# A change to a kernel

A Trainium2 kernel in raw Bass. Each change is traced through the code before it is run; then its result is given, and at the end why.

## The inputs

From the reference program:

~~~python
kernel_name = 'mk_gnn_preln_d4_gnn_r16_56ef97'
~~~

The reference program's inputs, by name, type and shape:

~~~text
x: float32 [3125, 128]
src: int32 [100000]
dst: int32 [100000]
edge_weight: float32 [100000]
L0_gnn_W_msg: float32 [2, 256, 256]
L0_gnn_b_msg: float32 [2, 256]
L0_gnn_W_ih: float32 [2, 384, 256]
L0_gnn_W_hh: float32 [2, 384, 128]
L0_gnn_b_ih: float32 [2, 384]
L0_gnn_b_hh: float32 [2, 384]
L1_gnn_W: float32 [128, 128]
L1_gnn_b: float32 [128]
L2_gnn_W_src: float32 [128, 128]
L2_gnn_b_src: float32 [128]
L2_gnn_W_dst: float32 [128, 128]
L2_gnn_b_dst: float32 [128]
L2_gnn_W_v: float32 [128, 128]
L2_gnn_b_v: float32 [128]
L3_gnn_W1: float32 [128, 128]
L3_gnn_b1: float32 [128]
L3_gnn_W_self: float32 [128, 128]
L3_gnn_W_neigh: float32 [128, 128]
L3_gnn_b_sage: float32 [128]
L3_gnn_W2: float32 [128, 128]
L3_gnn_b2: float32 [128]
~~~

## The kernel

This version passes the check below. Parts that the changes do not touch are left out, as marked.

~~~python
import concourse.bass as bass
from concourse import mybir
from contextlib import ExitStack
N = 3125
E = 100000
P = 128
F = 128
NBR = -(-N // P)
NB = 28
NG = NB // 4
TAIL = N - (NBR - 1) * P
TILE = 128
CT = 4
CE = CT * TILE
NC = 196
R = 4
IT = NC // R
EB = 7
TR = EB * P
# ... lines 20 to 24 left out
def build(nc, a, out):
    f32, bf16, i32 = mybir.dt.float32, mybir.dt.bfloat16, mybir.dt.int32
    ALU, ACT, AX = mybir.AluOpType, mybir.ActivationFunctionType, mybir.AxisListType
    ctx = ExitStack()
    with ctx:
        def sb(name, shape, dt=f32):
            return ctx.enter_context(nc.sbuf_tensor(name, shape, dt))
        def sem(name):
            return ctx.enter_context(nc.semaphore(name))
        def dram(name, shape, dt=f32):
            return nc.dram_tensor(name, shape, dt).ap()
        dst_rows = dram("dst_rows", (TR + 1, TILE), i32)
        keep_d = dram("keep_d", (TR * TILE,), bf16)
        cut_d = dram("cut_d", (TR * TILE,), bf16)
        wsum_d = dram("wsum_d", (TR * TILE, 1))
# ... lines 40 to 49 stand in the diff
        AT = V[:, :, :].rearrange("p b c -> p (b c)")
        VT = sb("VT", [P, NB * P])
        NWB = 29
        WT = sb("WT", [P, NWB, P])
        WD = sb("WD", [P, 5, P])
        brow = sb("brow", [1, 2 * 1024 + 512])
        bcol = sb("bcol", [P, 2])
        b1bc = sb("b1bc", [P, F])
        ident = sb("ident", [P, P])
        ones = sb("ones", [P, P])
# ... lines 60 to 66 stand in the diff
        prev_f = sb("prev_f", [P, EB])
# ... lines 68 to 73 stand in the diff
        cnt2 = sb("cnt2", [P, NB])
        trow = sb("trow", [P, NB])
        trow_i = sb("trow_i", [P, NB], i32)
        cum = sb("cum", [P, NB])
        last_i = sb("last_i", [P, NB], i32)
        deg = sb("deg", [P, NB])
        has = sb("has", [P, NB])
# ... lines 81 to 85 left out
        rstd = sb("rstd", [P, NB])
        tails = HTx[0:1, 0:2 * TR].rearrange("p (u t) -> p u t", u=2)
        carry = HTx[0:1, 2 * TR:3 * TR + 1]
# ... lines 89 to 103 stand in the diff
        rgate = D01[:, 0, 0:512]
        omz = D01[:, 0, 512:1024]
# ... lines 106 to 119 stand in the diff
        ld = sem("ld")
        ldw = sem("ldw")
# ... lines 122 to 127 stand in the diff
        rowg = sem("rowg")
        wg = sem("wg")
        sq = sem("sq")
# ... lines 131 to 135 left out
        tre = sem("tre")
        v_ready = sem("v_ready")
        a_ready = sem("a_ready")
        agg = sem("agg")
        tabst = sem("tabst")
        attst = [sem(f"attst{q}") for q in range(2)]
        mm = sem("mm")
        mev = sem("mev")
# ... lines 144 to 150 left out
        gath = [sem(f"gath{h}") for h in range(R)]
        scaled = sem("scaled")
        xt = sem("xt")
        scan = sem("scan")
        back = sem("back")
        ev = sem("ev")
        odma = [sem(f"odma{q}") for q in range(2)]
        mld = [sem(f"mld{h}") for h in range(R)]
# ... lines 159 to 165 stand in the diff
        SUM = [0, 1, 2, 4]
        def blocks_of(t):
            b = [("L0_gnn_W_msg", t, q, m) for q in range(2) for m in range(2)]
# ... lines 169 to 173 left out
        BQ = 2048
        B2 = 2048 + 384
        def fori(eng, p, body):
            if p == 0:
                body(0, True)
                with eng.Fori(1, IT) as i:
                    body(i, False)
            else:
                with eng.Fori(0, IT) as i:
                    body(i, False)
        @block.sync
        def _(sp):
# ... lines 186 to 210 left out
            sp.wait_ge(ld, 16 * 11)
            sp.dma_start(dst_rows[1:TR + 1, :].rearrange("(b p) e -> p b e", p=P), dst_i[:, :, :]).then_inc(dpad, 16)
            sp.dma_start(dst_rows[0:1, :], noprev[:, :]).then_inc(dpad, 16)
            sp.wait_ge(dpad, 32)
            sp.dma_start(prev_i[:, :], dst_rows[0:TR, TILE - 1:TILE].rearrange("(b p) o -> p (b o)", p=P), allow_slow_non_contiguous=True).then_inc(prevld, 16)
# ... lines 216 to 241 stand in the diff
                edge_pass(r, keep_d, lambda c: sp.wait_ge(ev, r * NC + c + 1), lambda c: sp.wait_ge(scan, r * NC + c + 1))
            sp.wait_ge(mev, MEV_L1)
            sp.dma_start(tabs[2].rearrange("(j p) f -> p j f", p=P), V[:, :, :]).then_inc(tabst, 16)
# ... lines 245 to 258 stand in the diff
            sp.wait_ge(zsem, 32)
        @block.gpsimd
# ... lines 261 to 266 stand in the diff
                               pattern=[[-1, P]], channel_multiplier=1).then_inc(cst, 1)
            def rows_of(dest, table, idx, done):
                pool.indirect_dma_start(dest, None, table, bass.IndirectOffsetOnAxis(ap=idx, axis=0)).then_inc(done, 16)
            pool.wait_ge(dpad, 32)
            pool.wait_ge(setup, 7)
# ... lines 272 to 277 left out
            def sum_pass(s, ntab):
                pool.wait_ge(tabst, ntab)
                def body(i, first):
                    for h in range(R):
# ... lines 282 to 305 stand in the diff
            node_rows(1)
            sum_pass(2, 48)
# ... lines 308 to 314 stand in the diff
            def turn4(bank, blocks):
                for k, b in enumerate(blocks):
                    last = nc.tensor.transpose(PS[:, bank, k * P:(k + 1) * P], b, ident[:, :])
                return last
# ... lines 319 to 329 left out
            for g in range(8):
                n = state["tr"]
                if n >= 2:
# ... lines 333 to 351 stand in the diff
                for b in range(EB):
                    last = nc.tensor.matmul(PS[0:1, 6 + b // 4, (b % 4) * P:(b % 4 + 1) * P] if u == 0 else PS[0:1, b // 4, (b % 4) * P:(b % 4 + 1) * P],
                                            t[:, b, P - 1:P], ident[:, :], start=True, stop=True)
            last.then_inc(pst, 1)
            pe.wait_ge(setup, 51)
            for b in range(EB):
                last = nc.tensor.matmul(PS[:, 6, b:b + 1], carry[0:1, b * P:(b + 1) * P], ones[0:1, 0:1], start=True, stop=True)
            last.then_inc(pst, 1)
            pe.wait_ge(setup, 101)
            pe.wait_ge(tre, 8)
            for j in range(NB):
                last = nc.tensor.matmul(PS[0:1, j // 4, (j % 4) * P:(j % 4 + 1) * P], cum[:, j:j + 1], ident[:, :], start=True, stop=True)
            last.then_inc(pst, 1)
# ... lines 365 to 370 stand in the diff
                C = s * NC
                CA = p * NC
                def body(i, first):
                    for h in range(R):
                        c, q = i * R + h, h % 2
                        if weighted:
                            pe.wait_ge(scaled, c + 1)
                        else:
                            pe.wait_ge(gath[h], 64 * (s * IT + i) + 64)
                        if not (first and h < 2):
                            pe.wait_ge(scan, C + c - 1)
                        turn4(q, [G[:, h, k, 0:F] for k in range(CT)]).then_inc(xt, 1)
                        pe.wait_ge(scan, C + c + 1)
                        if not (first and h < 2):
                            pe.wait_ge(ev, CA + c - 1)
# ... lines 386 to 409 stand in the diff
                pe.wait_ge(h_ready, r + 1)
                turn_nodes(lambda b: H[:, b, :])
# ... lines 412 to 417 left out
                for g in range(NG):
# ... lines 419 to 421 left out
                    for m in range(2):
                        nc.tensor.matmul(PS[:, 6 + m, :], WT[:, o + 2 * m, :], AT[:, n], start=True, stop=False)
                        nc.tensor.matmul(PS[:, 6 + m, :], WT[:, o + 2 * m + 1, :], VT[:, n], start=False, stop=False)
                        last = nc.tensor.matmul(PS[:, 6 + m, :], brow[0:1, BM(r) + m * P:BM(r) + (m + 1) * P], degrow[0:1, n], start=False, stop=True)
# ... lines 426 to 498 left out
        def _(act):
# ... lines 500 to 515 left out
            def sum_pass(s, p, weighted):
                CA = p * NC
                def body(i, first):
                    for h in range(R):
                        c, q = i * R + h, h % 2
                        if weighted:
                            act.wait_ge(gath[h], 64 * (s * IT + i) + 64)
                            act.sem_inc(turn, 1)
                            for k in range(CT):
                                last = nc.scalar.activation(G[:, h, k, 0:F], G[:, h, k, 0:F], ACT.Copy, scale=w_e[:, bass.ds(c * CT + k, 1)])
                            last.then_inc(scaled, 1)
# ... lines 527 to 550 stand in the diff
                take(groups(VT))
                sum_pass(r, r, False)
                take(groups(AT))
                for g in range(NG):
                    act.wait_ge(mm, state["mm"] + 1)
# ... lines 556 to 569 left out
            for g in range(NG):
                act.wait_ge(mm, state["mm"] + 1)
                for k in range(4):
                    last = nc.scalar.activation(V[:, 4 * g + k, :], PS[:, 6 + g % 2, k * P:(k + 1) * P], ACT.Copy, scale=dis[:, 4 * g + k:4 * g + k + 1])
# ... lines 574 to 576 left out
            sum_pass(2, 2, True)
            ln_sqrt(3)
            take(groups(HT))
# ... lines 580 to 587 stand in the diff
            take(groups(HT))
            for g in range(NG):
                act.wait_ge(mm, state["mm"] + 1)
                nc.scalar.activation(VT[:, g * 512:(g + 1) * 512], PS[:, 6 + g % 2, :], ACT.Relu, bias=bcol[:, 0:1]).then_inc(mev, 1)
# ... lines 592 to 595 left out
            for g in range(NG):
                act.wait_ge(mm, state["mm"] + 1)
                nc.scalar.activation(HT[:, g * 512:(g + 1) * 512], PS[:, 6 + g % 2, :], ACT.Relu, bias=bcol[:, 1:2]).then_inc(mev, 1)
# ... lines 599 to 605 stand in the diff
            chain = {"n": 0}
            def step(ins):
                chain["n"] += 1
                ins.then_inc(nstep, 1)
                dve.wait_ge(nstep, chain["n"])
            v = nc.vector
            v.memset(dst_i[:, :, :], NONE)
# ... lines 613 to 637 stand in the diff
            step(v.tensor_tensor(keep_t[:, :, 0], dst_f[:, :, 0], prev_f[:, :], ALU.is_equal))
# ... lines 639 to 680 stand in the diff
            dve.wait_ge(wg, 16 * NB)
            step(v.tensor_tensor(wlast[:, :], wlast[:, :], has[:, :], ALU.mult))
            step(v.tensor_scalar(wlast[:, :], wlast[:, :], 1.0, None, ALU.add))
            step(v.tensor_scalar(tmpn[:, :], wlast[:, :], 1e-30, None, ALU.max))
            v.reciprocal(tmpn[:, :], tmpn[:, :]).then_inc(setup, 1)
# ... lines 686 to 692 left out
            def layernorm(n):
# ... lines 694 to 698 left out
                step(v.tensor_reduce(tmpn[:, 0:NBR], h, AX.X, ALU.add))
                v.tensor_scalar(tmpn[:, 0:NBR], tmpn[:, 0:NBR], 1.0 / F, EPS, ALU.mult, ALU.add).then_inc(lnv, 1)
                dve.wait_ge(lns, n)
# ... lines 702 to 708 stand in the diff
                    dve.wait_ge(staged, s * (NC + R))
                for h in range(R):
                    stage_ahead(h, h * CT, staged)
# ... lines 712 to 718 stand in the diff
                        if not (first and h < 1):
                            dve.wait_ge(scan, C + c)
                        v.tensor_tensor_scan(ST[:, q, :], mring[:, h, :], PS[:, q, :], ST[:, 1 - q, CE - 1:CE], ALU.mult, ALU.add).then_inc(scan, 1)
# ... lines 722 to 760 stand in the diff
                dve.wait_ge(h_ready, r + 1)
                if r == 0:
# ... lines 763 to 797 left out
            r_ = slice(0, NBR)
# ... lines 799 to 801 left out
            step(v.tensor_tensor(A[:, r_, :], A[:, r_, :], b1bc[:, :].unsqueeze(1).to_broadcast([P, NBR, F]), ALU.add))
            step(v.tensor_tensor(X[:, r_, :], X[:, r_, :], A[:, r_, :], ALU.add))
            layernorm(3)
# ... lines 805 to 810 stand in the diff
            dve.wait_ge(h_ready, 5)
            sum_pass(3, 4)
            dve.wait_ge(agg, 16 * NBR * 5)
            v.tensor_tensor(A[:, r_, :], A[:, r_, :], bc(invdeg), ALU.mult).then_inc(a_ready, 1)
            dve.wait_ge(mev, MEV_L1 + 4 * NG)
            v.tensor_tensor(X[:, r_, :], X[:, r_, :], H[:, r_, :], ALU.add).then_inc(osem, 1)
# ... lines 817 to 823 stand in the diff
        "L3_gnn_W_neigh", "L3_gnn_b_sage", "L3_gnn_W2", "L3_gnn_b2"]
def kernel(**inputs):
# ... lines 826 to 838 left out
~~~

## The check

Each version is built for the chip and then run in the instruction-level simulator with its race detector on. The run must end, and the outputs must be finite and agree with the reference within bounds. A version can fail by a data race, a semaphore race, a deadlock, NaN or inf, wrong values, a read of memory that it has not written, or a refusal by the build. The simulator fills memory that was never written with NaN and refuses most reads of bytes that still belong to an earlier tile. The race detector takes semaphore waits and drains, with what follows from them, as order. Queue order serves between TensorE's matmuls and transposes, except in the row-tile case below; on another engine it does not order a compute instruction's write after an earlier compute instruction's read, whatever the distance. It also counts as data races, when nothing orders them, two engines on one PSUM bank and 32-partition quadrant, reads included; two matmuls from different row tiles of one tiling mode into one bank and quadrant; and two Pool instructions in which different Q7 cores both read or both write the same 16 partitions, the cores being counted from each operand's start partition. A wait on an engine's compute instruction covers its earlier compute instructions. Most reads of SBUF or PSUM bytes last written under another tensor's name are refused, padding included.

## Change 1, to the kernel above

~~~diff
--- before.py
+++ after.py
@@ -40,10 +40,13 @@
         tabs = [dram(f"tab{p}", (NB * P, F)) for p in range(4)]
         tab_sv = dram("tab_sv", (NB * P, 2 * F))
         tab_d = dram("tab_d", (NB * P, F))
-        run_d = dram("run_d", (NC * CE, F))
+        seg_d = dram("seg_d", (TR * TILE,), bf16)
+        run_d = dram("run_d", (NC * CE + NB * P, F))
+        frac_d = dram("frac_d", (NC * CE, 2 * F))
         X = sb("X", [P, NB, F])
-        H = sb("H", [P, NB, F])
-        A = sb("A", [P, NB, F])
+        AH = sb("AH", [P, NB, 2 * F])
+        A = AH[:, :, 0:F]
+        H = AH[:, :, F:2 * F]
         V = sb("V", [P, NB, F])
         HTx = sb("HTx", [P, NB * P + 1])
         HT = HTx[:, 0:NB * P]
@@ -60,7 +63,7 @@
         dst_i, src_i, w_t, dst_f = (VT[:, k * TR:(k + 1) * TR].rearrange("p (b e) -> p b e", e=TILE) for k in range(4))
         dst_i, src_i = dst_i.bitcast(i32), src_i.bitcast(i32)
         src_e = sb("src_e", [P, TR])
-        dst_e = sb("dst_e", [P, TR])
+        head_e = sb("head_e", [P, TR])
         w_e = sb("w_e", [P, TR])
         prev_i = sb("prev_i", [P, EB], i32)
         noprev = sb("noprev", [1, TILE], i32)
@@ -68,6 +71,12 @@
         zero = sb("zero", [P, TILE], bf16)
         keep_t = sb("keep_t", [P, EB, TILE], bf16)
         cut_t = sb("cut_t", [P, EB, TILE], bf16)
+        seg_t = sb("seg_t", [P, EB, TILE], bf16)
+        onesb = sb("onesb", [P, TILE], bf16)
+        identb = sb("identb", [P, P], bf16)
+        nident = sb("nident", [P, P])
+        tfirst_i = sb("tfirst_i", [P, EB], i32)
+        head_i = sb("head_i", [P, NB], i32)
         nval = sb("nval", [P, NB])
         nval_i = sb("nval_i", [P, NB], i32)
         cnt = sb("cnt", [P, NB])
@@ -89,15 +98,18 @@
         cprev = sb("cprev", [P, EB])
         row = HTx[0:1, :]
         degrow = sb("degrow", [1, NB * P])
-        stage = sb("stage", [P, R, 2, CT], i32)
-        G = sb("G", [P, R, CT, 3 * F])
+        stage = sb("stage", [P, R, CT], i32)
+        G = sb("G", [P, R, CT, 2 * F])
         mring = sb("mring", [P, R, CE], bf16)
         ST = sb("ST", [P, 2, CE])
-        OS = sb("OS", [P, 2, CE])
+        OSF = sb("OSF", [P, 2, CT, 2 * F])
+        OS = OSF[:, :, :, 0:F]
         RB = sb("RB", [P, 2, CE + 1])
         D01 = sb("D01", [P, 2, 2 * CE])
-        DN = sb("DN", [P, 2, CE])
-        NN = sb("NN", [P, 2, CE])
+        GZ = VT[:, 0:R * CE].rearrange("p (s k f) -> p s k f", s=R, f=F)
+        HM = VT[:, R * CE:(R + 2) * CE].rearrange("p (s e) -> p s e", s=2)
+        DN = HT[:, 0:2 * CE].rearrange("p (s e) -> p s e", s=2)
+        sring = HT[:, 2 * CE:4 * CE].bitcast(bf16).rearrange("p (s e) -> p s e", s=R)
         M2 = sb("M2", [P, 2, 2, 512])
         Ee, NV = M2[:, 0, :, :], M2[:, 1, :, :]
         big = G[:, :, :, :].rearrange("p a b c -> p (a b c)")
@@ -106,14 +118,16 @@
         cand = D01[:, 1, 0:512]
         tnh = D01[:, 1, 512:1024]
         WN = big[:, 0:NWB * P].rearrange("p (b c) -> p b c", c=P)
-        EV = big[:, 0:2 * 4 * 384].rearrange("p (s k c) -> p s k c", s=2, c=384)
+        EV = big[:, 0:2 * 4 * 256].rearrange("p (s k c) -> p s k c", s=2, c=256)
+        TF = M2[:, :, :, :].rearrange("p a b c -> p (a b c)")[:, 0:EB * F].rearrange("p (b f) -> p b f", f=F)
         P_t = V[:, 0:EB, :]
         lead = V[:, EB:2 * EB, :]
         fbc = V[:, 2 * EB:3 * EB, :]
         S_t = V[:, 3 * EB:4 * EB, :]
-        rows_i = A[:, :, :].bitcast(i32)
-        junk = H[:, 0:EB, :].rearrange("p b e -> p (b e)")
-        dclip = H[:, EB:2 * EB, :]
+        rows_i = A.bitcast(i32)
+        junk = H[:, 0:EB, :]
+        head_t = H[:, EB:2 * EB, :]
+        first_t = H[:, 3 * EB:4 * EB, :]
         src_f = H[:, 2 * EB:3 * EB, :]
         PS = ctx.enter_context(nc.psum_tensor("PS", [P, 8, 512], f32))
         cleared = sem("cleared")
@@ -122,6 +136,7 @@
         dpad = sem("dpad")
         prevld = sem("prevld")
         setup = sem("setup")
+        cst2 = sem("cst2")
         cst = sem("cst")
         pst = sem("pst")
         maskst = sem("maskst")
@@ -159,7 +174,17 @@
         ga = sem("ga")
         ge = sem("ge")
         gx = sem("gx")
-        gchain = sem("gchain")
+        gfront = sem("gfront")
+        gback = sem("gback")
+        hm = sem("hm")
+        dif = sem("dif")
+        dn0 = sem("dn0")
+        segm = sem("segm")
+        segst = sem("segst")
+        tfg = sem("tfg")
+        zsc = sem("zsc")
+        zt = sem("zt")
+        gld = [sem(f"gld{h}") for h in range(R)]
         gstaged = sem("gstaged")
         ggath = [sem(f"ggath{h}") for h in range(R)]
         block = ctx.enter_context(nc.Block())
@@ -216,26 +241,56 @@
             sp.wait_ge(setup, 5)
             sp.dma_start(keep_d.rearrange("(b p e) -> p b e", p=P, e=TILE), keep_t[:, :, :]).then_inc(maskst, 16)
             sp.dma_start(cut_d.rearrange("(b p e) -> p b e", p=P, e=TILE), cut_t[:, :, :]).then_inc(maskst, 16)
+            sp.wait_ge(segm, 1)
+            sp.dma_start(seg_d.rearrange("(b p e) -> p b e", p=P, e=TILE), seg_t[:, :, :]).then_inc(segst, 16)
             sp.wait_ge(setup, 100)
             sp.dma_start(wsum_d.rearrange("(b p e) o -> p b (e o)", p=P, e=TILE), S_t).then_inc(maskst, 16)
             def prefetch(h, chunk, mask):
                 sp.dma_start(mring[:, h, :], mask[bass.ds(chunk * CE, CE)].partition_broadcast(P)).then_inc(mld[h], 16)
-            def edge_pass(p, mask, src_ev, src_scan, K=1, D=0):
-                if p == 0:
+            def edge_pass(s, mask, src_ev, src_scan):
+                if s == 0:
                     sp.wait_ge(maskst, 48)
                 for h in range(R):
-                    if p > 0:
-                        sp.wait_ge(mld[h], 16 * 50 * p)
+                    if s > 0:
+                        sp.wait_ge(mld[h], 16 * 50 * s)
                     prefetch(h, h, mask)
                 def body(i, first):
                     for h in range(R):
                         c = i * R + h
                         src_ev(c)
                         sp.dma_start(run_d[bass.ds(c * CE, CE), :].rearrange("(k e) f -> e k f", e=TILE),
-                                     OS[:, h % 2, :].rearrange("e (k f) -> e k f", f=F)).then_inc(odma[h % 2], 16)
+                                     OS[:, h % 2, :, :]).then_inc(odma[h % 2], 16)
                         src_scan(c)
                         prefetch(h, c + R, mask)
-                fori(sp, p, body)
+                fori(sp, s, body)
+            def att_pass():
+                sp.wait_ge(segst, 16)
+                for q in range(2):
+                    sp.wait_ge(mld[2 * q], 16 * 50 * 3)
+                    sp.wait_ge(mld[2 * q + 1], 16 * 50 * 3)
+                def load(h, c):
+                    at = bass.ds(c * CE, CE)
+                    sp.dma_start(GZ[:, h, :, :], run_d[at, :].rearrange("(k e) f -> e k f", e=TILE)).then_inc(gld[h], 16)
+                    sp.dma_start(mring[:, h, :], cut_d[at].partition_broadcast(P)).then_inc(gld[h], 16)
+                    sp.dma_start(sring[:, h, :], seg_d[at].partition_broadcast(P)).then_inc(gld[h], 16)
+                def store(q, c):
+                    sp.wait_ge(ev, 3 * NC + c + 1)
+                    sp.dma_start(frac_d[bass.ds(c * CE, CE), :].rearrange("(k e) f -> e k f", e=TILE), OSF[:, q, :, :]).then_inc(odma[q], 16)
+                for h in range(R):
+                    load(h, h)
+                def body(i, first, last):
+                    for h in range(R):
+                        c = i * R + h
+                        if not last:
+                            sp.wait_ge(dif, c + 1)
+                            load(h, c + R)
+                        if not (first and h < 1):
+                            store((h + 1) % 2, c - 1)
+                body(0, True, False)
+                with sp.Fori(1, IT - 1) as i:
+                    body(i, False, False)
+                body(IT - 1, False, True)
+                store((NC - 1) % 2, NC - 1)
             for r in range(2):
                 sp.wait_ge(h_ready, r + 1)
                 sp.dma_start(tabs[r].rearrange("(j p) f -> p j f", p=P), H[:, :, :]).then_inc(tabst, 16)
@@ -245,14 +300,22 @@
             edge_pass(2, keep_d, lambda c: sp.wait_ge(ev, 2 * NC + c + 1), lambda c: sp.wait_ge(scan, 2 * NC + c + 1))
             for g in range(NG):
                 sp.wait_ge(mev, MEV_L2 + g + 1)
-                sp.dma_start(tab_sv[g * 512:(g + 1) * 512, :].rearrange("(k p) f -> p k f", p=P), EV[:, g % 2, :, 0:256]).then_inc(attst[g % 2], 16)
-                sp.dma_start(tab_d[g * 512:(g + 1) * 512, :].rearrange("(k p) f -> p k f", p=P), EV[:, g % 2, :, 256:384]).then_inc(attst[g % 2], 16)
-            edge_pass(3, cut_d, lambda c: sp.wait_ge(ev, 3 * NC + c + 1), lambda c: sp.wait_ge(gchain, GK * c + GD1))
+                sp.dma_start(tab_sv[g * 512:(g + 1) * 512, :].rearrange("(k p) f -> p k f", p=P), EV[:, g % 2, :, :]).then_inc(attst[g % 2], 16)
+            sp.dma_start(tab_d.rearrange("(j p) f -> p j f", p=P), V[:, :, :]).then_inc(tabst, 16)
+            sp.wait_ge(zsc, 16 * NBR)
+            sp.wait_ge(tfg, 16 * EB)
+            at_tiles = run_d[0:NC * CE, :].rearrange("(t e) f -> t (e f)", e=TILE)[:, 0:F]
+            nf = NC * CT // P
+            for b in range(nf):
+                sp.dma_start(at_tiles[b * P:(b + 1) * P, :], TF[:, b, :]).then_inc(zt, 16)
+            sp.dma_start(at_tiles[nf * P:NC * CT, :], TF[0:NC * CT - nf * P, nf, :]).then_inc(zt, 16)
+            sp.wait_ge(zt, 16 * (nf + 1))
+            att_pass()
             sp.wait_ge(tre, TRE_H1N)
             sp.dma_start(tabs[3].rearrange("(j p) f -> p j f", p=P), V[:, :, :]).then_inc(tabst, 16)
-            edge_pass(4, keep_d, lambda c: sp.wait_ge(ev, 4 * NC + c + 1), lambda c: sp.wait_ge(scan, 3 * NC + c + 1))
+            edge_pass(3, keep_d, lambda c: sp.wait_ge(ev, 4 * NC + c + 1), lambda c: sp.wait_ge(scan, 3 * NC + c + 1))
             for h in range(R):
-                sp.wait_ge(mld[h], 16 * 250)
+                sp.wait_ge(mld[h], 16 * 200)
             sp.wait_ge(osem, 1)
             sp.dma_start(out[0:(NBR - 1) * P, :].rearrange("(j p) f -> p j f", p=P), X[:, 0:NBR - 1, :]).then_inc(zsem, 16)
             sp.dma_start(out[(NBR - 1) * P:N, :], X[0:TAIL, NBR - 1, :]).then_inc(zsem, 16)
@@ -261,6 +324,10 @@
         def _(pool):
             pool.memset(ident[:, :], 0.0).then_inc(cst, 1)
             pool.memset(ones[:, :], 1.0).then_inc(cst, 1)
+            pool.memset(nident[:, :], 0.0).then_inc(cst2, 1)
+            pool.wait_ge(cst2, 1)
+            pool.affine_select(out=nident[:, :], in_=nident[:, :], compare_op=ALU.not_equal, fill=-1.0, base=0,
+                               pattern=[[-1, P]], channel_multiplier=1).then_inc(cst2, 1)
             pool.iota(nval_i[:, :], pattern=[[P, NB]], base=0, channel_multiplier=1).then_inc(cst, 1)
             pool.wait_ge(cst, 1)
             pool.affine_select(out=ident[:, :], in_=ident[:, :], compare_op=ALU.not_equal, fill=1.0, base=0,
@@ -282,24 +349,32 @@
                         pool.wait_ge(staged, s * (NC + R) + i * R + h + 1)
                         pool.sem_inc(turn, 1)
                         for k in range(CT):
-                            rows_of(G[:, h, k, 0:F], tabs[s], stage[:, h, 0, k:k + 1], gath[h])
+                            rows_of(G[:, h, k, 0:F], tabs[s], stage[:, h, k:k + 1], gath[h])
                 fori(pool, s, body)
             def att_pass():
+                pool.wait_ge(mev, MEV_L2 + NG)
+                for j in range(NBR):
+                    pool.indirect_dma_start(run_d, bass.IndirectOffsetOnAxis(ap=head_i[:, j:j + 1], axis=0), V[:, j, :], None).then_inc(zsc, 16)
+                pool.wait_ge(tabst, 64)
+                for b in range(EB):
+                    rows_of(TF[:, b, :], tab_d, tfirst_i[:, b:b + 1], tfg)
                 for q in range(2):
-                    pool.wait_ge(attst[q], 32 * ((NG + 1 - q) // 2))
+                    pool.wait_ge(attst[q], 16 * ((NG + 1 - q) // 2))
                 def body(i, first):
                     for h in range(R):
                         pool.wait_ge(gstaged, i * R + h + 1)
                         pool.sem_inc(turn, 1)
                         for k in range(CT):
-                            rows_of(G[:, h, k, 0:2 * F], tab_sv, stage[:, h, 0, k:k + 1], ggath[h])
-                            rows_of(G[:, h, k, 2 * F:3 * F], tab_d, stage[:, h, 1, k:k + 1], ggath[h])
+                            rows_of(G[:, h, k, :], tab_sv, stage[:, h, k:k + 1], ggath[h])
                 fori(pool, 1, body)
             def node_rows(p):
                 for q in range(2):
                     pool.wait_ge(odma[q], 16 * (NC // 2) * (p + 1))
                 for j in range(NBR):
-                    rows_of(A[:, j, :], run_d, last_i[:, j:j + 1], agg)
+                    if p == 3:
+                        rows_of(AH[:, j, :], frac_d, last_i[:, j:j + 1], agg)
+                    else:
+                        rows_of(A[:, j, :], run_d[0:NC * CE, :], last_i[:, j:j + 1], agg)
             sum_pass(0, 16)
             node_rows(0)
             sum_pass(1, 32)
@@ -308,7 +383,7 @@
             node_rows(2)
             att_pass()
             node_rows(3)
-            sum_pass(3, 64)
+            sum_pass(3, 80)
             node_rows(4)
         @block.tensor
         def _(pe):
@@ -333,19 +408,16 @@
                     pe.wait_ge(tre, n - 1)
                 turn4(4 + n % 2, [WN[:, b, :] for b in range(4 * g, min(4 * g + 4, NWB))]).then_inc(tr, 1)
                 state["tr"] += 1
-            for n, (tab, need) in enumerate(((src_f, 1), (dclip, 2), (w_t, 2))):
+            for n, (tab, need) in enumerate(((src_f, 1), (w_t, 1))):
                 pe.wait_ge(setup, need)
-                if n == 2:
-                    pe.wait_ge(pst, 1)
-                    pe.wait_ge(setup, 4)
-                    pe.wait_ge(ld, 16 * 11)
+                pe.wait_ge(ld, 16 * 11)
                 b0 = 2 * (n % 2)
                 for b in range(EB):
                     last = nc.tensor.transpose(PS[:, b0 + b // 4, (b % 4) * P:(b % 4 + 1) * P], tab[:, b, :], ident[:, :])
                 last.then_inc(pst, 1)
             pe.wait_ge(setup, 6)
             for b in range(EB):
-                last = nc.tensor.matmul(PS[:, 2 + b // 4, (b % 4) * P:(b % 4 + 1) * P], fbc[:, b, :], ident[:, :], start=True, stop=True)
+                last = nc.tensor.matmul(PS[:, 6 + b // 4, (b % 4) * P:(b % 4 + 1) * P], fbc[:, b, :], ident[:, :], start=True, stop=True)
             last.then_inc(pst, 1)
             pe.wait_ge(setup, 50)
             for u, t in enumerate((P_t, lead)):
@@ -365,6 +437,10 @@
             pe.wait_ge(setup, 103)
             for j in range(NB):
                 last = nc.tensor.matmul(PS[:, 7, j:j + 1], degrow[0:1, j * P:(j + 1) * P], ones[0:1, 0:1], start=True, stop=True)
+            last.then_inc(pst, 1)
+            pe.wait_ge(segm, 1)
+            for b in range(EB):
+                last = nc.tensor.transpose(PS[:, b // 4, (b % 4) * P:(b % 4 + 1) * P], head_t[:, b, :], ident[:, :])
             last.then_inc(pst, 1)
             pe.wait_ge(setup, 104)
             def sum_pass(s, p, weighted):
@@ -386,24 +462,43 @@
                         turn4(2 + q, [ST[:, q, k * P:(k + 1) * P] for k in range(CT)]).then_inc(back, 1)
                 fori(pe, s, body)
             def att_pass():
-                def body(i, first):
+                pe.wait_ge(cst2, 2)
+                def front(i, h, c, young):
+                    q = h % 2
+                    pe.wait_ge(ggath[h], 64 * i + 64)
+                    pe.wait_ge(hm, c + 1)
+                    if not young:
+                        pe.wait_ge(gfront, GF * (c - 2) + 1)
+                        pe.wait_ge(gback, GB * (c - 2) + 1)
+                    for k in range(CT):
+                        o = PS[:, q, k * P:(k + 1) * P]
+                        nc.tensor.matmul(o, G[:, h, k, 0:F], ident[:, :], start=True, stop=False)
+                        nc.tensor.matmul(o, GZ[:, h, k, :], HM[:, q, k * P:(k + 1) * P], start=False, stop=True)
+                    turn4(6 + q, [G[:, h, k, F:2 * F] for k in range(CT)]).then_inc(ga, 1)
+                def turn_back(q, c, young):
+                    pe.wait_ge(gback, GB * c + GB)
+                    pe.wait_ge(ev, 3 * NC + c)
+                    turn4(2, [ST[:, q, k * P:(k + 1) * P] for k in range(CT)])
+                    turn4(3, [DN[:, q, k * P:(k + 1) * P] for k in range(CT)]).then_inc(back, 1)
+                def body(i, first, final):
                     for h in range(R):
                         c, q = i * R + h, h % 2
-                        pe.wait_ge(ggath[h], 128 * i + 128)
+                        if not (final and h == R - 1):
+                            front(i + (h + 1) // R, (h + 1) % R, c + 1, first and h < 1)
+                        pe.wait_ge(gfront, GF * c + 3)
                         if not (first and h < 2):
-                            pe.wait_ge(gchain, GK * (c - 2) + GNV)
-                        for k in range(CT):
-                            o = PS[:, q, k * P:(k + 1) * P]
-                            nc.tensor.matmul(o, G[:, h, k, 0:F], ident[:, :], start=True, stop=False)
-                            nc.tensor.matmul(o, G[:, h, k, 2 * F:3 * F], ident[:, :], start=False, stop=True)
-                        turn4(6 + q, [G[:, h, k, F:2 * F] for k in range(CT)]).then_inc(ga, 1)
-                        pe.wait_ge(gchain, GK * c + GQ)
-                        if not (first and h < 2):
-                            pe.wait_ge(ev, 3 * NC + c - 1)
-                        turn4(2 + q, [NN[:, q, k * P:(k + 1) * P] for k in range(CT)]).then_inc(back, 1)
-                body(0, True)
-                with pe.Fori(1, IT) as i:
-                    body(i, False)
+                            pe.wait_ge(gx, c - 1)
+                        nc.tensor.matmul(PS[:, 4 + q, :], ident[:, :], RB[:, q, 0:CE], start=True, stop=False)
+                        nc.tensor.matmul(PS[:, 4 + q, :], nident[:, :], RB[:, q, 1:CE + 1], start=False, stop=False)
+                        nc.tensor.matmul(PS[:, 4 + q, :], identb[:, :], mring[:, h, :], start=False, stop=True).then_inc(dif, 1)
+                        if not (first and h < 1):
+                            turn_back(1 - q, c - 1, first)
+                front(0, 0, 0, True)
+                body(0, True, False)
+                with pe.Fori(1, IT - 1) as i:
+                    body(i, False, False)
+                body(IT - 1, False, True)
+                turn_back((NC - 1) % 2, NC - 1, False)
             st = {"mm": 0, "gr": 0}
             for r in range(2):
                 o = r * 13
@@ -527,24 +622,39 @@
                         act.wait_ge(back, CA + c + 1)
                         if not (first and h < 2):
                             act.wait_ge(odma[q], 16 * (p * (NC // 2) + i * 2 + h // 2))
-                        nc.scalar.activation(OS[:, q, :], PS[:, 2 + q, :], ACT.Copy).then_inc(ev, 1)
+                        nc.scalar.activation(OS[:, q, :, :], PS[:, 2 + q, :].rearrange("p (k f) -> p k f", f=F), ACT.Copy).then_inc(ev, 1)
                 fori(act, s, body)
             def att_pass():
-                def body(i, first):
+                def fifth(q, c, young):
+                    act.wait_ge(ga, c + 1)
+                    if not young:
+                        act.wait_ge(gfront, GF * (c - 2) + GF)
+                    nc.scalar.activation(Ee[:, q, :], PS[:, q, :], ACT.Copy, scale=0.2).then_inc(ge, 1)
+                def take_out(q, c, k):
+                    act.wait_ge(back, 3 * NC + c + 1)
+                    act.wait_ge(odma[q], 16 * k)
+                    for b, o in ((2, 0), (3, F)):
+                        last = nc.scalar.activation(OSF[:, q, :, o:o + F], PS[:, b, :].rearrange("p (k f) -> p k f", f=F), ACT.Copy)
+                    last.then_inc(ev, 1)
+                def body(i, first, final):
                     for h in range(R):
                         c, q = i * R + h, h % 2
-                        act.wait_ge(ga, c + 1)
+                        if not (final and h == R - 1):
+                            fifth(1 - q, c + 1, first and h < 1)
+                        act.wait_ge(dif, c + 1)
                         if not (first and h < 2):
-                            act.wait_ge(gchain, GK * (c - 2) + GD1)
-                        nc.scalar.activation(Ee[:, q, :], PS[:, q, :], ACT.Copy, scale=0.2).then_inc(ge, 1)
-                        act.wait_ge(gchain, GK * c + GD1)
-                        nc.scalar.activation(D01[:, q, :], D01[:, q, :], ACT.Exp).then_inc(gx, 1)
-                        act.wait_ge(back, 3 * NC + c + 1)
-                        act.wait_ge(odma[q], 16 * (3 * (NC // 2) + i * 2 + h // 2))
-                        nc.scalar.activation(OS[:, q, :], PS[:, 2 + q, :], ACT.Copy).then_inc(ev, 1)
-                body(0, True)
-                with act.Fori(1, IT) as i:
-                    body(i, False)
+                            act.wait_ge(gback, GB * (c - 2) + GB)
+                        nc.scalar.activation(D01[:, q, 0:CE], PS[:, 4 + q, :], ACT.Exp)
+                        act.wait_ge(gfront, GF * c + GF)
+                        nc.scalar.activation(D01[:, q, CE:2 * CE], D01[:, q, CE:2 * CE], ACT.Exp).then_inc(gx, 1)
+                        if not (first and h < 1):
+                            take_out(1 - q, c - 1, 3 * (NC // 2) + i * 2 + (h + 1) // 2 - 1)
+                fifth(0, 0, True)
+                body(0, True, False)
+                with act.Fori(1, IT - 1) as i:
+                    body(i, False, False)
+                body(IT - 1, False, True)
+                take_out((NC - 1) % 2, NC - 1, 4 * (NC // 2) - 1)
             ln_sqrt(1)
             for r in range(2):
                 take(groups(HT))
@@ -580,8 +690,9 @@
             for g in range(NG):
                 act.wait_ge(mm, state["mm"] + 1)
                 if g >= 2:
-                    act.wait_ge(attst[g % 2], 32 * (g // 2))
-                nc.scalar.activation(EV[:, g % 2, :, :], PS[:, 0:4, 0:384], ACT.Copy).then_inc(mev, 1)
+                    act.wait_ge(attst[g % 2], 16 * (g // 2))
+                nc.scalar.activation(EV[:, g % 2, :, :], PS[:, 0:4, 0:256], ACT.Copy)
+                nc.scalar.activation(V[:, 4 * g:4 * g + 4, :], PS[:, 0:4, 256:384], ACT.Copy).then_inc(mev, 1)
                 state["mm"] += 1
             att_pass()
             ln_sqrt(4)
@@ -599,7 +710,7 @@
                 state["mm"] += 1
             for g in range(NG):
                 act.wait_ge(mm, state["mm"] + 1)
-                nc.scalar.activation(H[:, 4 * g:4 * g + 4, :].rearrange("p k c -> p (k c)"), PS[:, 6 + g % 2, :], ACT.Relu).then_inc(mev, 1)
+                nc.scalar.activation(H[:, 4 * g:4 * g + 4, :], PS[:, 6 + g % 2, :].rearrange("p (k c) -> p k c", c=P), ACT.Relu).then_inc(mev, 1)
                 state["mm"] += 1
         @block.vector
         def _(dve):
@@ -613,25 +724,23 @@
             v.memset(src_i[:, :, :], 0)
             v.memset(noprev[:, :], -1)
             v.memset(w_t[:, :, :], 0.0).then_inc(cleared, 2)
-            step(v.memset(H[:, NBR:NB, :], 0.0))
+            step(v.memset(onesb[:, :], 1.0))
             v.memset(X[:, NBR - 1:NB, :], 0.0).then_inc(cleared, 2)
             step(v.memset(carry[:, 0:1], 0.0))
             step(v.memset(zero[:, :], 0.0))
             step(v.memset(ST[:, :, :], 0.0))
             step(v.memset(RB[:, :, :], 0.0))
-            step(v.memset(DN[:, :, :], 0.0))
-            step(v.memset(NN[:, :, :], 0.0))
             dve.wait_ge(cleared, 4)
             dve.wait_ge(ld, 16 * 11)
             v.tensor_copy(src_f, src_i[:, :, :]).then_inc(setup, 1)
             step(v.tensor_copy(dst_f[:, :, :], dst_i[:, :, :]))
-            v.tensor_scalar(dclip, dst_f[:, :, :], float(NB * P - 1), None, ALU.min).then_inc(setup, 1)
+            step(v.tensor_scalar(prev_f[:, :], dst_f[:, :, 0], float(NB * P - 1), None, ALU.min))
+            step(v.tensor_copy(tfirst_i[:, :], prev_f[:, :]))
             dve.wait_ge(cst, 4)
             dve.wait_ge(pst, 1)
             pv = PS[:, :, :].rearrange("p b c -> p (b c)")
-            v.tensor_copy(src_e[:, :], pv[:, 0:TR]).then_inc(setup, 1)
-            dve.wait_ge(pst, 2)
-            v.tensor_copy(dst_e[:, :], pv[:, 1024:1024 + TR]).then_inc(setup, 1)
+            v.tensor_copy(src_e[:, :], pv[:, 0:TR]).then_inc(setup, 3)
+            step(v.tensor_copy(identb[:, :], ident[:, :]))
             dve.wait_ge(prevld, 16)
             step(v.tensor_copy(prev_f[:, :], prev_i[:, :]))
             v.tensor_tensor(keep_t[:, :, 1:TILE], dst_f[:, :, 1:TILE], dst_f[:, :, 0:TILE - 1], ALU.is_equal)
@@ -639,42 +748,59 @@
             v.tensor_scalar(cut_t[:, :, :], keep_t[:, :, :], BIG, -BIG, ALU.mult, ALU.add).then_inc(setup, 1)
             v.tensor_copy(fbc, dst_f[:, :, 0:1].to_broadcast([P, EB, P])).then_inc(setup, 1)
             step(v.tensor_copy(nval[:, :], nval_i[:, :]))
+            step(v.tensor_scalar(src_f, keep_t[:, :, :], -1.0, 1.0, ALU.mult, ALU.add))
+            step(v.memset(src_f[:, :, 0], 0.0))
+            for b in range(EB):
+                step(v.tensor_tensor_scan(first_t[:, b, :], onesb[:, :], src_f[:, b, :], 0.0, ALU.mult, ALU.add))
+            step(v.tensor_copy(seg_t[:, :, :], first_t))
+            step(v.memset(src_f[:, :, 0], 1.0))
+            step(v.scalar_tensor_tensor(head_t, first_t, 1.0, src_f, ALU.add, ALU.mult))
+            v.tensor_scalar(head_t, head_t, -1.0, None, ALU.add).then_inc(segm, 1)
+            dve.wait_ge(pst, 2)
+            step(v.tensor_copy(w_e[:, :], pv[:, 1024:1024 + TR]))
             dve.wait_ge(pst, 3)
-            step(v.tensor_copy(w_e[:, :], pv[:, 0:TR]))
-            dve.wait_ge(pst, 4)
             for j in range(NB):
-                step(v.tensor_scalar(junk, pv[:, 1024:1024 + TR], nval[:, j:j + 1], 0.0, ALU.is_le, ALU.add, accum_out=cnt[:, j:j + 1]))
+                step(v.tensor_scalar(junk, pv[:, 3072:3072 + TR].rearrange("p (b e) -> p b e", e=TILE), nval[:, j:j + 1], 0.0, ALU.is_le, ALU.add, accum_out=cnt[:, j:j + 1]))
             step(v.tensor_scalar(trow[:, :], cnt[:, :], 1.0, 1.0, ALU.max, ALU.mult))
             v.tensor_copy(trow_i[:, :], trow[:, :]).then_inc(setup, 1)
             for b in range(EB):
                 v.tensor_tensor_scan(P_t[:, b, :], keep_t[:, b, :], w_t[:, b, :], 0.0, ALU.mult, ALU.add)
                 last = v.tensor_tensor_scan(lead[:, b, :], keep_t[:, b, :], zero[:, :], 1.0, ALU.mult, ALU.add)
             last.then_inc(setup, 43)
-            dve.wait_ge(pst, 5)
+            dve.wait_ge(pst, 4)
             v.tensor_copy(tails[:, 0, :], pv[0:1, 3072:3072 + TR])
             step(v.tensor_copy(tails[:, 1, :], pv[0:1, 0:TR]))
             v.tensor_tensor_scan(carry[:, 1:TR + 1], tails[:, 1, :], tails[:, 0, :], 0.0, ALU.mult, ALU.add).then_inc(setup, 1)
-            dve.wait_ge(pst, 6)
+            dve.wait_ge(pst, 5)
             step(v.tensor_copy(cprev[:, :], PS[:, 6, 0:EB]))
             for b in range(EB):
                 last = v.scalar_tensor_tensor(S_t[:, b, :], lead[:, b, :], cprev[:, b:b + 1], P_t[:, b, :], ALU.mult, ALU.add)
             last.then_inc(setup, 49)
             dve.wait_ge(rowg, 16 * NB)
             for j in range(NB):
-                step(v.tensor_scalar(junk[:, 0:TILE], rows_i[:, j, :], nval[:, j:j + 1], 0.0, ALU.is_le, ALU.add, accum_out=cnt2[:, j:j + 1]))
+                step(v.tensor_scalar(junk[:, 0, :], rows_i[:, j, :], nval[:, j:j + 1], 0.0, ALU.is_le, ALU.add, accum_out=cnt2[:, j:j + 1]))
             step(v.tensor_scalar(trow[:, :], trow[:, :], -1.0, float(TILE), ALU.add, ALU.mult))
             v.tensor_tensor(cum[:, :], trow[:, :], cnt2[:, :], ALU.add).then_inc(setup, 1)
             dve.wait_ge(setup, 101)
             step(v.tensor_scalar(trow[:, :], cum[:, :], -1.0, 0.0, ALU.add, ALU.max))
             v.tensor_copy(last_i[:, :], trow[:, :]).then_inc(setup, 1)
-            dve.wait_ge(pst, 7)
+            dve.wait_ge(pst, 6)
             step(v.memset(row[:, 0:1], 0.0))
             step(v.tensor_copy(row[:, 1:NB * P + 1], pv[0:1, 0:NB * P]))
             v.tensor_tensor(degrow[:, :], row[:, 1:NB * P + 1], row[:, 0:NB * P], ALU.subtract).then_inc(setup, 1)
-            dve.wait_ge(pst, 8)
+            dve.wait_ge(pst, 7)
             v.tensor_copy(deg[:, :], PS[:, 7, 0:NB]).then_inc(setup, 1)
             dve.wait_ge(setup, 104)
             step(v.tensor_scalar(has[:, :], deg[:, :], 1.0, None, ALU.min))
+            step(v.tensor_tensor(cum[:, :], cum[:, :], deg[:, :], ALU.subtract))
+            step(v.tensor_scalar(trow[:, :], nval[:, :], float(NC * CE), None, ALU.add))
+            step(v.tensor_tensor(cum[:, :], cum[:, :], trow[:, :], ALU.subtract))
+            step(v.tensor_tensor(cum[:, :], cum[:, :], has[:, :], ALU.mult))
+            step(v.tensor_tensor(cum[:, :], cum[:, :], trow[:, :], ALU.add))
+            step(v.tensor_copy(head_i[:, :], cum[:, :]))
+            dve.wait_ge(pst, 8)
+            step(v.tensor_copy(head_e[:, :], pv[:, 0:TR]))
+            step(v.memset(H[:, NBR:NB, :], 0.0))
             step(v.tensor_scalar(invdeg[:, :], deg[:, :], 1.0, None, ALU.max))
             step(v.reciprocal(invdeg[:, :], invdeg[:, :]))
             step(v.tensor_tensor(invdeg[:, :], invdeg[:, :], has[:, :], ALU.mult))
@@ -702,7 +828,7 @@
                 step(v.reciprocal(rstd[:, 0:NBR], rstd[:, 0:NBR]))
                 v.scalar_tensor_tensor(h, c, 0.0, bc(rstd), ALU.max, ALU.mult).then_inc(h_ready, 1)
             def stage_ahead(h, tile, done):
-                v.tensor_scalar(stage[:, h, 0, :], src_e[:, bass.ds(tile, CT)], 0.0, None, ALU.add).then_inc(done, 1)
+                v.tensor_scalar(stage[:, h, :], src_e[:, bass.ds(tile, CT)], 0.0, None, ALU.add).then_inc(done, 1)
             def sum_pass(s, p):
                 C = s * NC
                 if s:
@@ -712,7 +838,7 @@
                 def body(i, first):
                     for h in range(R):
                         c, q = i * R + h, h % 2
-                        dve.wait_ge(mld[h], 16 * (50 * p + i) + 16)
+                        dve.wait_ge(mld[h], 16 * (50 * s + i) + 16)
                         dve.wait_ge(xt, C + c + 1)
                         if not (first and h < 2):
                             dve.wait_ge(back, p * NC + c - 1)
@@ -722,39 +848,56 @@
                         stage_ahead(h, (c + R) * CT, staged)
                 fori(dve, s, body)
             def att_pass():
-                def stage_both(h, tile):
-                    v.tensor_scalar(stage[:, h, 0, :], src_e[:, bass.ds(tile, CT)], 0.0, None, ALU.add)
-                    v.tensor_scalar(stage[:, h, 1, :], dst_e[:, bass.ds(tile, CT)], 0.0, None, ALU.add).then_inc(gstaged, 1)
                 dve.wait_ge(staged, 3 * (NC + R))
+                dve.wait_ge(tre, TRE_L2)
+                dve.wait_ge(mm, MEV_L2 + NG)
                 for h in range(R):
-                    stage_both(h, h * CT)
-                def body(i, first):
+                    stage_ahead(h, h * CT, gstaged)
+                v.memset(DN, 0.0).then_inc(dn0, 1)
+                dve.wait_ge(dn0, 1)
+                def heads(i, h, c):
+                    dve.wait_ge(gld[h], 48 * i + 48)
+                    v.tensor_tensor(HM[:, h % 2, :].rearrange("p (k e) -> p k e", e=TILE),
+                                    sring[:, h, :].rearrange("p (k e) -> p k e", e=TILE),
+                                    head_e[:, bass.ds(c * CT, CT)].unsqueeze(2).to_broadcast([P, CT, TILE]),
+                                    ALU.is_equal).then_inc(hm, 1)
+                def part_a(i, h, c, young, chunk0, final):
+                    q = h % 2
+                    dve.wait_ge(ge, c + 1)
+                    v.tensor_tensor(Ee[:, q, :], PS[:, q, :], Ee[:, q, :], ALU.max).then_inc(gfront, 1)
+                    v.tensor_copy(RB[:, q, 0:1], RB[:, 1 - q, CE:CE + 1]).then_inc(gfront, 1)
+                    dve.wait_ge(gfront, GF * c + 2)
+                    v.tensor_tensor_scan(RB[:, q, 1:CE + 1], mring[:, h, :], Ee[:, q, :], RB[:, q, 0:1], ALU.add, ALU.max).then_inc(gfront, 1)
+                    if not (final and h >= 2):
+                        heads(i + (h + 2) // R, (h + 2) % R, c + 2)
+                    stage_ahead(h, (c + R) * CT, gstaged)
+                    dve.wait_ge(gfront, GF * c + 3)
+                    if not young:
+                        dve.wait_ge(gback, GB * (c - 2) + GB)
+                    v.tensor_tensor(D01[:, q, CE:2 * CE], Ee[:, q, :], RB[:, q, 1:CE + 1], ALU.subtract).then_inc(gfront, 1)
+                def part_b(q, c, young, chunk0):
+                    dve.wait_ge(gx, c + 1)
+                    v.tensor_tensor(NV[:, q, :], D01[:, q, CE:2 * CE], PS[:, 6 + q, :], ALU.mult).then_inc(gback, 1)
+                    if not young:
+                        dve.wait_ge(back, 3 * NC + c - 1)
+                    if not chunk0:
+                        dve.wait_ge(gback, GB * c)
+                    v.tensor_tensor_scan(DN[:, q, :], D01[:, q, 0:CE], D01[:, q, CE:2 * CE], DN[:, 1 - q, CE - 1:CE], ALU.mult, ALU.add).then_inc(gback, 1)
+                    dve.wait_ge(gback, GB * c + 1)
+                    v.tensor_tensor_scan(ST[:, q, :], D01[:, q, 0:CE], NV[:, q, :], ST[:, 1 - q, CE - 1:CE], ALU.mult, ALU.add).then_inc(gback, 1)
+                def body(i, first, final):
                     for h in range(R):
-                        c, q = i * R + h, h % 2
-                        def done(ins, n, wait=True):
-                            ins.then_inc(gchain, 1)
-                            if wait:
-                                dve.wait_ge(gchain, GK * c + n)
-                        dve.wait_ge(mld[h], 16 * (50 * 3 + i) + 16)
-                        dve.wait_ge(ge, c + 1)
-                        done(v.tensor_tensor(Ee[:, q, :], PS[:, q, :], Ee[:, q, :], ALU.max), 1, False)
-                        done(v.tensor_copy(RB[:, q, 0:1], RB[:, 1 - q, CE:CE + 1]), 2)
-                        done(v.tensor_tensor_scan(RB[:, q, 1:CE + 1], mring[:, h, :], Ee[:, q, :], RB[:, q, 0:1], ALU.add, ALU.max), 3)
-                        done(v.tensor_tensor(D01[:, q, 0:CE], RB[:, q, 0:CE], mring[:, h, :], ALU.add), 4)
-                        done(v.tensor_tensor(D01[:, q, 0:CE], D01[:, q, 0:CE], RB[:, q, 1:CE + 1], ALU.subtract), 5, False)
-                        done(v.tensor_tensor(D01[:, q, CE:2 * CE], Ee[:, q, :], RB[:, q, 1:CE + 1], ALU.subtract), GD1, False)
-                        stage_both(h, (c + R) * CT)
-                        dve.wait_ge(gx, c + 1)
-                        done(v.tensor_tensor(NV[:, q, :], D01[:, q, CE:2 * CE], PS[:, 6 + q, :], ALU.mult), GNV)
-                        done(v.tensor_tensor_scan(DN[:, q, :], D01[:, q, 0:CE], D01[:, q, CE:2 * CE], DN[:, 1 - q, CE - 1:CE], ALU.mult, ALU.add), 8)
-                        if not (first and h < 2):
-                            dve.wait_ge(back, 3 * NC + c - 1)
-                        done(v.tensor_tensor_scan(ST[:, q, :], D01[:, q, 0:CE], NV[:, q, :], ST[:, 1 - q, CE - 1:CE], ALU.mult, ALU.add), 9, False)
-                        done(v.reciprocal(D01[:, q, CE:2 * CE], DN[:, q, :]), 10)
-                        done(v.tensor_tensor(NN[:, q, :], ST[:, q, :], D01[:, q, CE:2 * CE], ALU.mult), GQ, False)
-                body(0, True)
-                with dve.Fori(1, IT) as i:
-                    body(i, False)
+                        c = i * R + h
+                        part_a(i, h, c, first and h < 2, first and h < 1, final)
+                        if not (first and h < 1):
+                            part_b(1 - h % 2, c - 1, first and h < 3, first and h < 2)
+                heads(0, 0, 0)
+                heads(0, 1, 1)
+                body(0, True, False)
+                with dve.Fori(1, IT - 1) as i:
+                    body(i, False, False)
+                body(IT - 1, False, True)
+                part_b((NC - 1) % 2, NC - 1, False, False)
             layernorm(1)
             st = {"gr": 0}
             for r in range(2):
@@ -805,6 +948,8 @@
             dve.wait_ge(h_ready, 4)
             att_pass()
             dve.wait_ge(agg, 16 * NBR * 4)
+            step(v.reciprocal(H[:, r_, :], H[:, r_, :]))
+            step(v.tensor_tensor(A[:, r_, :], A[:, r_, :], H[:, r_, :], ALU.mult))
             step(v.tensor_tensor(A[:, r_, :], A[:, r_, :], bc(has), ALU.mult))
             step(v.tensor_tensor(X[:, r_, :], X[:, r_, :], A[:, r_, :], ALU.add))
             layernorm(4)
@@ -817,7 +962,8 @@
 MEV_L1 = 3 * NG
 MEV_L2 = 3 * NG
 TRE_H1N = 8 + 10 * NG
-GK, GD1, GNV, GQ = 11, 6, 7, 11
+TRE_L2 = 8 + 8 * NG
+GF, GB = 4, 3
 _INS = ["x", "src", "dst", "edge_weight", "L0_gnn_W_msg", "L0_gnn_b_msg", "L0_gnn_W_ih", "L0_gnn_W_hh",
         "L0_gnn_b_ih", "L0_gnn_b_hh", "L1_gnn_W", "L1_gnn_b", "L2_gnn_W_src", "L2_gnn_b_src", "L2_gnn_W_dst",
         "L2_gnn_b_dst", "L2_gnn_W_v", "L2_gnn_b_v", "L3_gnn_W1", "L3_gnn_b1", "L3_gnn_W_self",
~~~

### Trace

1. The diff in order.
 - Tensors: `run_d` grows by NB*P rows. `seg_d` and `frac_d` are new. `A` and `H` become halves of `AH`. `OS` is half of `OSF`. `GZ`, `HM` lie in `VT`; `DN`, `sring` in `HT`; `TF` in `M2`.
 - Setup: `head_e` replaces `dst_e`. New are `seg_t`, `onesb`, `identb`, `nident`, `tfirst_i` and `head_i`. `setup` and `pst` counts move, and `fbc` goes to banks 6 and 7.
 - SP: `seg_d` and `tab_d` stores, `zt` stores into `run_d`, a new `att_pass`.
 - Pool: `nident`, scatters on `zsc`, `TF` gathers, 256-wide gathers.
 - PE, ACT, DVE: a skewed attention pipeline on `ga`, `ge`, `gfront`, `gback`, `hm`, `dif`, `gx`, `back`, `ev`. The division moves after `node_rows(3)`.

2. Space. `G` shrinks 8192 B, and `DN` and `NN` free 8192 B. `OSF` adds 4096 B, masks and identities about 3 KiB. The total falls. `big` has 4*4*256 = 4096 floats; `WN` needs 29*128 = 3712 and `EV` 2048. `GZ` plus `HM` use 3072 of 3584 columns. `sring` is 1024 floats, or 2048 bf16 = R*CE.

3. Setup counts. `setup`: 1, +3 = 4, cut 5, fbc 6, `trow_i` 7, +43 = 50, carry 51, +49 = 100, then 101 to 104. These meet the waits 5, 6, 7, 50, 51, 100, 101, 103, 104. `pst`: src 1, w 2, fbc 3, tails 4, carry 5, cum 6, deg 7, head 8, as DVE waits.
 Banks: src 0-1, w 2-3, fbc 6-7. Tails reuse 6-7 and 0-1 after 50, when DVE has finished its `src_e` and count reads. Head transposes reuse 0-1 after 103, past the row copy. The removed waits lose their purpose because `fbc` no longer shares banks 2-3.

4. Are the `H` scratch views overwritten early? `src_f` is rewritten after `pst` 1, when its transpose is finished. `head_t` is in blocks 7-13, `first_t` 21-27, `junk` 0-6. `H[:, NBR:NB]` is zeroed after `pst` 8. Dependent DVE operations go through `step`. `rows_i` is the other half of `AH`, so `rowg` gathers do not meet `junk`.

5. Head indices. `head_i` is `cum - deg` where `has` is 1, else NC*CE + n. The greatest spare row is 100352 + 3199 = 103551, below 103936. Nodes with edges have distinct heads and spare rows are distinct, so scatter addresses do not repeat.
 Tile firsts come from `tfirst_i`, clipped to 3583; V writes all 28 blocks, so `tab_d` is fully written. `nf` is 6 and the remainder 16: 784 tiles. SP waits `zsc` 400 and `tfg` 112 before its overlapping `zt` writes, then `zt` 112 before the first `GZ` load.

6. Does `GZ` bring NaN through non-head rows multiplied by zero? `edge_pass(2)` has already written all NC*CE rows, so the unscattered rows hold finite earlier sums. `HM[j, e]` is one where `seg[e]` equals row j's segment and j is its head; other rows hold -1 in `head_e`, so their `HM` is zero. The product GZ.T @ HM has shape [F, e], matching G.T @ ident. Padding tiles yield finite waste.

7. Waits into attention. `tabst` is 48 after `tabs[2]`, 64 after `tab_d`, 80 after `tabs[3]`, matching Pool's 64 and 80. `tab_d` is issued before SP waits on `zsc`, so there is no cycle. `attst` is 4*16 and 3*16. `TF` is read by `zt`; ACT's `Ee` follows through `gld`, `hm` and `ga`. DVE's `DN` memset waits `mm` 4*NG, after the HT matmuls. The expression 8+8*NG fits three takes per round, one for L1, one for L2; some of those lines are omitted.

8. First trips. PE runs front(0), then front(1), dif(0). DVE has heads 0 and 1, then part_a(0), part_a(1), part_b(0). ACT runs fifth(0), fifth(1), both exponentials for 0. front(1) needs only `hm` 2 and its gather. part_a(1) needs `ge` 2, obtainable without part_b(0). No first-trip wait closes a cycle.

9. Middle trip c. front(c+1) waits `gback` 3(c-1)+1. That needs part_a(c), `gx` c and turn_back(c-3), all from PE body c-1 or earlier. dif(c) waits `gfront` 4c+3. turn_back(c-1) waits `gback` 3c and `ev` 3NC+c-1. ACT take_out(c-1) follows it, and SP store(c-1) follows `ev`. SP's load c+4 precedes that store and needs only dif(c). The chain advances.

10. Could a slot be reused too soon?
 - `G`, `stage`: part_a(c) has `ge` c+1, hence front(c) is complete, before staging c+4.
 - `HM`: heads(c+2) follows the same wait.
 - `GZ`, `mring`, `sring`: load c+4 waits dif(c), after front, heads and the DVE scan.
 - `RB`: part_a(c) has fifth(c), issued after ACT waited dif(c-2); the DVE subtract is ordered through `gfront`.
 - `D01`: DVE waits `gback` 3(c-2)+3, ACT the same, so both scans are finished.
 - `DN`, `ST`: part_b(c) waits `back` 3NC+c-1 for turn_back(c-2), and `gback` 3c for the prior carry read.
 These are semaphores, which the Trainium skill's VectorE page names among the cures for same-engine read-after-write.

11. PSUM banks. Banks 0-1 wait `gfront` 4(c-2)+1, after ACT and DVE read. Banks 6-7 wait the NV increment. Banks 4-5 wait `gx` c-1. Banks 2-3 wait `ev`. The Trainium skill's PSUM page makes another engine's access to one bank and quadrant a collision; each pair is separated. In each 128-column accumulation, start and finish are adjacent before the next start clears the bank's bits, as that page demands.

12. Output counts. take_out's k is 3*98 plus 2i-1, 2i, 2i, 2i+1 for h=0 to 3, equal to (c-1)//2. The final k is 391 = 294+97. Odd and even stores total 98 each, so `node_rows(3)` waits 392*16 correctly. Last trip: heads stop at 195, loads at 195, and `gld` reaches 48*49. The final pass uses `mld` 16*(150+i)+16 and SP closes at 3200.

13. Values. dif is previous RB minus next RB plus cut, the old D0 in another order. `DN` starts at zero, and the first edge's cut extinguishes the old `ST`. Nodes without edges gather row 0 or another real edge's positive denominator, then `has` clears them. The `H` half is free before layernorm(4) rewrites it.

14. Weighing: the riskiest new access is the overlapped reuse of `RB` and `mring` by PE while DVE and SP move on. `act.wait_ge(dif, c + 1)` before a later fifth, and `sp.wait_ge(dif, c + 1)` before the load, close it. A small doubt remains over the several in-flight scatters into `run_d`, whose addresses are distinct. The forecast is a pass.

Verdict before the run: it passes the check (chance of passing: 77 in 100).

### Result

The version passed the check.

## Why change 1 passed

A near version deadlocked:

~~~text
DeadlockException: Deadlock detected!
simulate(): machine quiescent with 5 timeline(s) still parked — deadlock:
  Core 0: PE waits for DVE, DVE waits for SP, SP waits for ACT, ACT waits for PE.
  The program has branches, so an instruction said to be still to come may never run.
  Core 0: PE is stuck at I-3861 (RegisterAlu, just before kernel.py:392): scan (Sem140) is 588 and must be >= 589. DVE I-6164 (TensorScalarPtr, kernel.py:847) would add 1, but comes 3 instructions after I-6392, where DVE is stuck; 3 more instructions would add to it.
[cut]
~~~

From that version to this one:

~~~diff
--- before.py
+++ after.py
@@ -375,5 +375,5 @@
                         rows_of(AH[:, j, :], frac_d, last_i[:, j:j + 1], agg)
                     else:
-                        rows_of(A[:, j, :], run_d, last_i[:, j:j + 1], agg)
+                        rows_of(A[:, j, :], run_d[0:NC * CE, :], last_i[:, j:j + 1], agg)
             sum_pass(0, 16)
             node_rows(0)
@@ -839,5 +839,5 @@
                     for h in range(R):
                         c, q = i * R + h, h % 2
-                        dve.wait_ge(mld[h], 16 * (50 * p + i) + 16)
+                        dve.wait_ge(mld[h], 16 * (50 * s + i) + 16)
                         dve.wait_ge(xt, C + c + 1)
                         if not (first and h < 2):
~~~

One place that is easy to break is the mask count for the last edge pass. Attention now loads its masks on `gld[h]`, so it no longer adds to `mld[h]`. `edge_pass` runs four times, with s = 0 to 3, and adds 50 increments of 16 per slot each time (one before the loop, 49 inside). When the fourth pass starts, `mld[h]` therefore stands at 16·150 = 2400, and its first prefetch makes it 2416.

DVE calls `sum_pass(3, 4)`: s counts the sum passes, p also counts attention. The passing line `dve.wait_ge(mld[h], 16 * (50 * s + i) + 16)` asks 2416 at i = 0.

The near version multiplied by `p` and asked 3216, while SP cannot go past its first store without `ev` 785. The message fits. `scan` is 588 = 3·196, so no scan of the fourth sum pass has run, and PE needs 589. The ring follows: the message has DVE waiting for SP just before its scan, and `mld` is the only semaphore raised by SP that `sum_pass` waits on there; SP waits for ACT's `ev`, ACT for PE's `back`, PE for DVE's `scan`.

The rule comes from the code: a wait must count only increments its producer can make before it blocks on work that comes after that wait. The printed message does not name DVE's semaphore. The other differing line only narrows the table that `node_rows` gathers from; it changes no wait and no increment, so the `mld` line is the one that removes the hang.

The trace in hindsight. The forecast was right. Step 12 decided it: "The final pass uses `mld` 16*(150+i)+16 and SP closes at 3200" recounts to 2416 at i = 0 and 16·200 = 3200 at the end. It gave this one clause and did not set s = 3 against p = 4, the exact point on which the near version hung.

Step 3 gives a false reason: the removed waits on `pst` 1 and `setup` 4 stood under `n == 2`, where the `w_t` transposes reused banks 0-1 of `src_f`; they lose their purpose because `w_t` now goes to banks 2-3, free since `dclip` is gone, and not because of `fbc`. This slip does not change the outcome. In step 7 the fit of 8 + 8·NG rests partly on left-out lines, as it says. The pass settles step 14's doubt over the in-flight scatters for the simulator only; no run on the chip is shown.

To carry over. When a pass moves its loads to a new semaphore, recount every later absolute wait on the old one, and check whether its multiplier counts the passes that still increment it or all passes.
